# A change to a kernel

A Trainium2 kernel in raw Bass. Each change is traced through the code before it is run; then its result is given, and at the end why.

## The inputs

From the reference program:

~~~python
kernel_name = 'mk_gnn_preln_d2_gnn_r32_db7d26'
~~~

The reference program's inputs, by name, type and shape:

~~~text
x: float32 [96, 1024]
src: int32 [1632]
dst: int32 [1632]
edge_type_5: int32 [1632]
edge_type_8: int32 [1632]
L0_gnn_edge_type_weights: float32 [4]
L0_gnn_wq: float32 [1024, 1024]
L0_gnn_bq: float32 [1024]
L0_gnn_wk: float32 [1024, 1024]
L0_gnn_bk: float32 [1024]
L0_gnn_wv: float32 [1024, 1024]
L0_gnn_bv: float32 [1024]
L0_gnn_wiq: float32 [1024, 1024]
L0_gnn_biq: float32 [1024]
L0_gnn_wik: float32 [1024, 1024]
L0_gnn_bik: float32 [1024]
L0_gnn_wiv: float32 [1024, 1024]
L0_gnn_biv: float32 [1024]
L0_gnn_wo: float32 [1024, 1024]
L0_gnn_bo: float32 [1024]
L1_gnn_weight: float32 [8, 1024, 1024]
L1_gnn_root: float32 [1024, 1024]
L1_gnn_bias: float32 [1024]
L1_gnn_w_gate: float32 [2048, 1024]
L1_gnn_b_gate: float32 [1024]
~~~

## The kernel

This version passes the check below.

~~~python
from contextlib import ExitStack
import numpy as np
import concourse.bass as bass
from concourse import mybir
F32 = mybir.dt.float32
F32R = mybir.dt.float32r
F16 = mybir.dt.float16
I32 = mybir.dt.int32
ALU = mybir.AluOpType
ACT = mybir.ActivationFunctionType
AX = mybir.AxisListType
P = 128
LN_EPS = 1e-5
NO_EDGE = -1e30
WQ, WK, WIQ, WIK, WV, WIV, WO, ROOT, REL0 = range(9)
RELATIONS = 8
WG_X, WG_U = REL0 + RELATIONS, REL0 + RELATIONS + 1
PIECES = 4
SEQUENCE = [WQ, WK, WIQ, WIK, WV, WIV, WO, ROOT, WG_X, *range(REL0, REL0 + RELATIONS), WG_U]
KINDS = [0, 2, 1, 3]
SLOTS = 6
B_Q, B_K, B_IQ, B_IK, B_V, B_IV, B_O, B_U, B_Z = range(9)
TAKEN = [WQ, WK, WIQ, WIK, WV, WIV, WO, REL0 + RELATIONS - 1]
def gnn_kernel(nc, x, weights, biases, edge_columns, edge_rows, type_weights, out):
    N, D = x.shape
    C = D // P
    HALF = D // 2
    CH = C // 2
    R = RELATIONS
    HEADS = 16
    HD = D // HEADS
    HH = HEADS // 2
    HQ = HH // 2
    EP = edge_columns.shape[0]
    EC = edge_columns.shape[1] // 4
    E = EP * EC
    BANK_CHUNKS = EC // 4
    SCALE = float(HD) ** -0.5
    N_PIECES = PIECES * len(SEQUENCE)
    TW = N * CH
    NB = biases.shape[0]
    assert D == 1024 and N % 32 == 0 and N <= P and EC == 16 and EP <= P
    assert weights.shape[0] == N_PIECES
    with ExitStack() as ctx:
        def sb(name, shape, dt=F32):
            return ctx.enter_context(nc.sbuf_tensor(name, shape, dt))
        def sem(name):
            return ctx.enter_context(nc.semaphore(name))
        raw = sb("raw", [P, SLOTS, CH * HALF])
        x_sb = sb("x_sb", [N, D])
        rows = sb("rows", [N, D])
        v2 = sb("v2", [P, D])
        out_rows = sb("out_rows", [N, D])
        hT = sb("hT", [P, C * N])
        qT = sb("qT", [P, C * N])
        kT = sb("kT", [P, C * N])
        q2T = sb("q2T", [P, C * N])
        k2T = sb("k2T", [P, C * N])
        xT = sb("xT", [P, C * N])
        uT = sb("uT", [P, C * N])
        gateT = sb("gateT", [P, C * N])
        baseT = sb("baseT", [P, C * N])
        outT = sb("outT", [P, C * N])
        mean = sb("mean", [P, C, R * N])
        centredT, squareT, h2T = qT, q2T, kT
        chunk_sum = k2T[:, 0:4 * N].rearrange("p (t n) -> p t n", n=N)
        x1_diag, x1_scale = k2T[0:N, 4 * N:5 * N], k2T[:, 5 * N:6 * N]
        inv_width = sb("inv_width", [P, HD])
        rT = uT
        scale_diag, scale_all = k2T[0:N, 0:N], k2T[:, N:2 * N]
        attn = sb("attn", [N, HEADS * N])
        attnT = sb("attnT", [N, HEADS * N])
        msgs = [sb(f"msgs_{s}", [N, D], F32R) for s in ("high", "low")]
        counts = sb("counts", [N, R * N], F32R)
        per_count = sb("per_count", [P, R * N])
        bias_rows = sb("bias_rows", [NB * C, P])
        bias_cols = sb("bias_cols", [P, NB * C])
        ident = sb("ident", [P, P])
        ones = sb("ones", [P, P], F32R)
        pow_args = sb("pow_args", [N, 2])
        stats = sb("stats", [N, 2, 6])
        ones_f = sb("ones_f", [N, P])
        moments = sb("moments", [N, 4])
        row_max = sb("row_max", [N, HEADS])
        row_sum = sb("row_sum", [N, HEADS])
        row_inv = sb("row_inv", [N, HEADS])
        edge_i = sb("edge_i", [EP, 4 * EC], I32)
        edge_f = sb("edge_f", [EP, 4 * EC])
        edge_tmp = sb("edge_tmp", [EP, 6 * EC])
        key_mul = sb("key_mul", [2, EP], F16)
        node_iota = sb("node_iota", [EP, R * N], F16)
        src_hot = sb("src_hot", [EP, EC, N], F16)
        dst_hot = sb("dst_hot", [EP, EC, N], F16)
        base_i = sb("base_i", [EP, EC], I32)
        tw_in = sb("tw_in", [N, 4])
        tw = sb("tw", [N, 16])
        mask = sb("mask", [N, N])
        mask_t = sb("mask_t", [N, 4, N])
        code_i = sb("code_i", [N, N], I32)
        code_f = sb("code_f", [N, N])
        code_m = sb("code_m", [N, 2, N])
        row_i = mean[0:2, :, :].rearrange("p c n -> p (c n)").bitcast(I32)[:, 0:E]
        row_h = out_rows[0:2, :].bitcast(F16)[:, 0:E]
        iota_i = per_count[0:EP, :].bitcast(I32)
        same_key = v2[0:EP, :].bitcast(F16)[:, 0:EC * EP].rearrange("p (c e) -> p c e", e=EP)
        rel_hot = mean[0:EP, :, :].rearrange("p c n -> p (c n)").bitcast(F16)[:, 0:EC * R * N]\
            .rearrange("p (e n) -> p e n", n=R * N)
        acc = [ctx.enter_context(nc.psum_tensor(f"acc{i}", [P, 2, HALF], F32)) for i in range(2)]
        turn = ctx.enter_context(nc.psum_tensor("turn", [P, 2, HALF], F32))
        side = ctx.enter_context(nc.psum_tensor("side", [P, 2, HALF], F32))
        x_landed = [sem(f"x_landed{b}") for b in range(2)]
        bias_landed = sem("bias_landed")
        rows_landed = sem("rows_landed")
        edges_landed = sem("edges_landed")
        types_landed = sem("types_landed")
        raw_landed = [sem(f"raw_landed{s}") for s in range(SLOTS)]
        out_landed = sem("out_landed")
        piece_used = sem("piece_used")
        consts_ready = sem("consts_ready")
        vec = sem("vec")
        pool = sem("pool")
        x_turned = sem("x_turned")
        x_biased = sem("x_biased")
        bias_turned = sem("bias_turned")
        bias_ready = sem("bias_ready")
        moments_ready = sem("moments_ready")
        scale_ready = sem("scale_ready")
        diag_ready = sem("diag_ready")
        scale_shown = sem("scale_shown")
        scale_taken = sem("scale_taken")
        h_scaled = sem("h_scaled")
        normed = sem("normed")
        h_turned = sem("h_turned")
        h_ready = sem("h_ready")
        taken = sem("taken")
        edges_ready = sem("edges_ready")
        row_ready = sem("row_ready")
        iota_made = sem("iota_made")
        iota_ready = sem("iota_ready")
        keys_shown = sem("keys_shown")
        keys_compared = sem("keys_compared")
        same_masked = sem("same_masked")
        dup_found = sem("dup_found")
        code_ready = sem("code_ready")
        src_hot_ready = sem("src_hot_ready")
        dst_equal = sem("dst_equal")
        dst_hot_ready = sem("dst_hot_ready")
        rel_hot_ready = sem("rel_hot_ready")
        codes_shown = sem("codes_shown")
        codes_taken = sem("codes_taken")
        code_decoded = sem("code_decoded")
        type_w_ready = sem("type_w_ready")
        soft = sem("soft")
        mask_ready = sem("mask_ready")
        counted = sem("counted")
        counts_taken = sem("counts_taken")
        totals_shown = sem("totals_shown")
        totals_taken = sem("totals_taken")
        per_count_ready = sem("per_count_ready")
        scores_shown = sem("scores_shown")
        scores_taken = sem("scores_taken")
        max_ready = sem("max_ready")
        shifted = sem("shifted")
        exp_ready = sem("exp_ready")
        inv_ready = sem("inv_ready")
        probs_ready = sem("probs_ready")
        attn_turned = sem("attn_turned")
        attn_taken = sem("attn_taken")
        v2_turned = sem("v2_turned")
        v2_ready = sem("v2_ready")
        mixed = sem("mixed")
        mix_ready = sem("mix_ready")
        rows_turned = sem("rows_turned")
        chunks_summed = sem("chunks_summed")
        mean_shown = sem("mean_shown")
        centred = sem("centred")
        r_ready = sem("r_ready")
        squared = sem("squared")
        squares_summed = sem("squares_summed")
        var_shown = sem("var_shown")
        var_ready = sem("var_ready")
        x1_diag_ready = sem("x1_diag_ready")
        x1_scale_shown = sem("x1_scale_shown")
        h2_ready = sem("h2_ready")
        root_taken = sem("root_taken")
        msgs_high = sem("msgs_high")
        msgs_low = sem("msgs_low")
        sums_shown = sem("sums_shown")
        mean_ready = sem("mean_ready")
        tanh_ready = sem("tanh_ready")
        gate_ready = sem("gate_ready")
        z_taken = sem("z_taken")
        z_shown = sem("z_shown")
        out_made = sem("out_made")
        out_turned = sem("out_turned")
        out_ready = sem("out_ready")
        out_first = sem("out_first")
        def edges(k):
            return edge_f[:, k * EC:(k + 1) * EC]
        src_f, dst_f, type5_f, type8_f = (edges(k) for k in range(4))
        tmp = [edge_tmp[:, k * EC:(k + 1) * EC] for k in range(6)]
        key_f, rel_key_f, code_e, base_f, dup_f, zero_f = tmp
        def first_piece(m):
            return PIECES * SEQUENCE.index(m)
        def done_at(m, b):
            return first_piece(m) + 3 + b
        def taken_at(m, b):
            return 2 * TAKEN.index(m) + b + 1
        def bank(t, b):
            return t[:, b, 0:TW]
        def half(t, b):
            return t[:, b * TW:(b + 1) * TW]
        def cols(t, b):
            return t[:, b * HALF:(b + 1) * HALF]
        def fourth(t, q):
            return t[:, q * D // 4:(q + 1) * D // 4]
        def h_turn(q):
            return (turn, acc[1])[q // 2][:, q % 2, 0:2 * N]
        def by_chunk(ap):
            return ap.rearrange("p (c n) -> p c n", n=N)
        def bias_of(m, b):
            at = m * C + b * CH
            return bias_cols[:, at:at + CH].rearrange("p (c a) -> p c a", a=1).to_broadcast([P, CH, N])
        block = ctx.enter_context(nc.Block())
        @block.sync
        def _(sp):
            def fetch(n):
                where = PIECES * SEQUENCE[n // PIECES] + KINDS[n % PIECES]
                if n >= SLOTS:
                    sp.wait_ge(piece_used, n - SLOTS + 1)
                sp.dma_start(raw[:, n % SLOTS, :], weights[where]).then_inc(raw_landed[n % SLOTS], 16)
            sp.dma_start(cols(x_sb, 0), cols(x, 0)).then_inc(x_landed[0], 16)
            for n in range(N_PIECES):
                fetch(n)
            sp.wait_ge(out_ready, 1)
            sp.dma_start(out[:, D - P:D], out_rows[:, D - P:D]).then_inc(out_landed, 16)
            sp.wait_ge(out_landed, 48)
        @block.gpsimd
        def _(gp):
            own = [0]
            def step(ins):
                own[0] += 1
                ins.then_inc(pool, 1)
                gp.wait_ge(pool, own[0])
            step(gp.memset(ident[:, :], 0.0))
            gp.affine_select(out=ident[:, :], in_=ident[:, :], compare_op=ALU.not_equal, fill=1.0, base=0,
                             pattern=[[-1, P]], channel_multiplier=1).then_inc(consts_ready, 1)
            gp.memset(ones[:, :].bitcast(F32), 1.0).then_inc(consts_ready, 1)
            gp.memset(ones_f[:, :], 1.0).then_inc(consts_ready, 1)
            gp.memset(inv_width[:, :], 1.0 / D).then_inc(consts_ready, 1)
            gp.memset(pow_args[:, 0:1], LN_EPS).then_inc(consts_ready, 1)
            gp.memset(pow_args[:, 1:2], -0.5).then_inc(consts_ready, 1)
            gp.iota(iota_i, [[1, R * N]], base=0, channel_multiplier=0).then_inc(iota_made, 1)
            gp.wait_ge(consts_ready, 6)
            def inverse_root():
                gp.tensor_tensor(moments[:, 3:4], moments[:, 2:3], pow_args[:, 1:2],
                                 ALU.pow).then_inc(scale_ready, 1)
            gp.wait_ge(moments_ready, 1)
            step(gp.tensor_tensor(moments[:, 2:3], moments[:, 1:2], pow_args[:, 0:1], ALU.add))
            inverse_root()
            step(gp.memset(key_mul[:, :], 1.0))
            gp.memset(key_mul[0:1, :], float(N)).then_inc(edges_ready, 1)
            gp.wait_ge(edges_landed, 16)
            step(gp.tensor_copy(edge_f[:, :], edge_i[:, :]))
            step(gp.tensor_scalar(zero_f, src_f, float(N), None, ALU.mult))
            gp.tensor_tensor(key_f, zero_f, dst_f, ALU.add).then_inc(edges_ready, 1)
            step(gp.tensor_scalar(dup_f, type8_f, float(N), None, ALU.mult))
            gp.tensor_tensor(rel_key_f, dup_f, dst_f, ALU.add).then_inc(edges_ready, 1)
            step(gp.tensor_scalar(zero_f, type5_f, 0.0, 4.0, ALU.is_equal, ALU.mult))
            step(gp.tensor_tensor(code_e, type5_f, zero_f, ALU.add))
            step(gp.iota(base_i[:, :], [[8, EC]], base=8, channel_multiplier=0))
            step(gp.tensor_copy(base_f, base_i[:, :]))
            step(gp.tensor_tensor(code_e, code_e, base_f, ALU.add))
            gp.wait_ge(keys_compared, 4)
            gp.affine_select(out=same_key[:, :, :], in_=same_key[:, :, :], compare_op=ALU.is_gt, fill=0.0,
                             base=0, pattern=[[0, EC], [1, EP]], channel_multiplier=-1).then_inc(same_masked, 1)
            gp.wait_ge(dup_found, 1)
            step(gp.tensor_scalar(zero_f, dup_f, 0.0, None, ALU.is_equal))
            gp.tensor_tensor(code_e, code_e, zero_f, ALU.mult).then_inc(code_ready, 1)
            gp.wait_ge(code_decoded, 1)
            gp.wait_ge(type_w_ready, 1)
            step(gp.tensor_scalar(code_m[:, 0, :], code_f[:, :], 0.0, 4.0, ALU.is_equal, ALU.mult))
            step(gp.tensor_tensor(code_m[:, 1, :], code_m[:, 0, :], ident[0:N, 0:N], ALU.mult))
            step(gp.tensor_tensor(code_m[:, 0, :], code_f[:, :], code_m[:, 1, :], ALU.add))
            gp.tensor_scalar(mask[:, :], code_m[:, 0, :], 0.0, NO_EDGE, ALU.is_equal, ALU.mult).then_inc(pool, 1)
            for k in range(4):
                gp.tensor_scalar(mask_t[:, k, :], code_m[:, 0, :], float(k + 1), tw[:, 12 + k:13 + k],
                                 ALU.is_equal, ALU.mult).then_inc(pool, 1)
            own[0] += 5
            gp.wait_ge(pool, own[0])
            for k in range(3):
                step(gp.tensor_tensor(mask[:, :], mask[:, :], mask_t[:, k, :], ALU.add))
            gp.tensor_tensor(mask[:, :], mask[:, :], mask_t[:, 3, :], ALU.add).then_inc(mask_ready, 1)
            gp.wait_ge(var_ready, 1)
            inverse_root()
        @block.scalar
        def _(act):
            act.dma_start(cols(x_sb, 1), cols(x, 1)).then_inc(x_landed[1], 16)
            act.dma_start(bias_rows[:, :], biases.rearrange("m (c p) -> (m c) p", p=P)).then_inc(bias_landed, 16)
            act.dma_start(row_i, edge_rows).then_inc(rows_landed, 16)
            act.dma_start(edge_i[:, :], edge_columns).then_inc(edges_landed, 16)
            act.dma_start(tw_in[:, :], type_weights.to_broadcast([N, 4])).then_inc(types_landed, 16)
            act.wait_ge(bias_turned, 1)
            act.activation(bias_cols[:, :], acc[1][:, 1, 0:NB * C], ACT.Copy).then_inc(bias_ready, 1)
            for q in range(4):
                act.wait_ge(h_turned, q + 1)
                act.activation(rT[:, 2 * q * N:2 * (q + 1) * N], h_turn(q), ACT.Copy).then_inc(h_ready, 1)
            act.wait_ge(rows_landed, 16)
            act.activation(row_h, row_i, ACT.Copy).then_inc(row_ready, 1)
            act.wait_ge(iota_made, 1)
            act.activation(node_iota[:, :], iota_i, ACT.Copy).then_inc(iota_ready, 1)
            act.wait_ge(types_landed, 16)
            act.activation(tw[:, 0:4], tw_in[:, :], ACT.Abs).then_inc(soft, 1)
            act.activation(tw[:, 8:12], tw_in[:, :], ACT.Relu).then_inc(soft, 1)
            act.wait_ge(soft, 2)
            act.activation(tw[:, 4:8], tw[:, 0:4], ACT.Exp, scale=-1.0).then_inc(soft, 1)
            act.wait_ge(soft, 3)
            act.activation(tw[:, 0:4], tw[:, 4:8], ACT.Ln, bias=1.0).then_inc(soft, 1)
            def exponentials(h):
                act.wait_ge(shifted, h + 1)
                span = attn[:, h * HH * N:(h + 1) * HH * N]
                act.activation(span, span, ACT.Exp).then_inc(exp_ready, 1)
            def take_attn(h):
                act.wait_ge(attn_turned, h + 1)
                act.activation(attnT[:, h * HH * N:(h + 1) * HH * N].rearrange("p (b m) -> p b m", b=2),
                               (side, turn)[h][0:N, :, 0:HQ * N], ACT.Copy).then_inc(attn_taken, 1)
            def take_v2(b):
                act.wait_ge(v2_turned, b + 1)
                act.activation(cols(v2, b)[0:N, :], turn[0:N, b, :], ACT.Copy).then_inc(v2_ready, 1)
            def take_mix(b):
                act.wait_ge(mixed, b + 1)
                act.activation(half(hT, b), bank(turn, b), ACT.Copy).then_inc(mix_ready, 1)
            exponentials(0)
            exponentials(1)
            take_attn(0)
            take_attn(1)
            take_v2(0)
            take_v2(1)
            take_mix(0)
            take_mix(1)
            for b in range(2):
                act.wait_ge(centred, b + 1)
                act.activation(half(hT, b), half(centredT, b), ACT.Relu).then_inc(r_ready, 1)
            for b in range(2):
                act.activation(half(squareT, b), half(centredT, b), ACT.Square).then_inc(squared, 1)
            act.wait_ge(counted, EC)
            for b in range(2):
                act.activation(half(counts, b), side[0:N, b, 0:TW], ACT.Copy).then_inc(counts_taken, 1)
            act.wait_ge(totals_shown, 1)
            act.activation(per_count[:, :].rearrange("p (b n) -> p b n", b=2), side[:, :, 0:TW],
                           ACT.Copy).then_inc(totals_taken, 1)
            for b in range(2):
                act.wait_ge(rows_turned, b + 1)
                act.activation(cols(msgs[0], b), turn[0:N, b, :], ACT.Copy).then_inc(msgs_high, 1)
            for b in range(2):
                act.wait_ge(taken, taken_at(TAKEN[-1], b))
                act.activation(half(gateT, b), half(uT, b), ACT.Tanh).then_inc(tanh_ready, 1)
            act.wait_ge(out_turned, 1)
            act.activation(cols(out_rows, 0), turn[0:N, 0, :], ACT.Copy).then_inc(out_first, 1)
            act.wait_ge(out_first, 1)
            act.dma_start(cols(out, 0), cols(out_rows, 0)).then_inc(out_landed, 16)
            act.wait_ge(out_turned, 2)
            act.activation(out_rows[:, HALF:D - P], turn[0:N, 1, 0:3 * P], ACT.Copy).then_inc(out_first, 1)
            act.wait_ge(out_first, 2)
            act.dma_start(out[:, HALF:D - P], out_rows[:, HALF:D - P]).then_inc(out_landed, 16)
            act.wait_ge(out_landed, 48)
        @block.vector
        def _(dve):
            own = [0]
            def step(ins):
                own[0] += 1
                ins.then_inc(vec, 1)
                dve.wait_ge(vec, own[0])
            def take(m, b, dst, bias):
                dve.wait_ge(piece_used, done_at(m, b))
                a = acc[1 if SEQUENCE.index(m) % 2 or m >= ROOT else 0]
                dve.tensor_tensor(by_chunk(half(dst, b)), by_chunk(bank(a, b)), bias_of(bias, b),
                                  ALU.add).then_inc(taken, 1)
            def take_both(m, dst, bias):
                for b in range(2):
                    take(m, b, dst, bias)
            def aggregate():
                own[0] += 2
                dve.wait_ge(vec, own[0])
                return dve.bn_aggr(moments[:, 0:2], stats[:, :, :])
            for b in range(2):
                dve.wait_ge(x_landed[b], 16)
                dve.bn_stats(stats[:, b, :], cols(x_sb, b)).then_inc(vec, 1)
            aggregate().then_inc(moments_ready, 1)
            dve.wait_ge(moments_ready, 1)
            for q in range(4):
                dve.tensor_scalar(fourth(rows, q), fourth(x_sb, q), moments[:, 0:1], 0.0,
                                  ALU.subtract, ALU.max).then_inc(normed, 1)
            dve.wait_ge(scale_ready, 1)
            dve.tensor_scalar(scale_diag[:, :], ident[0:N, 0:N], moments[:, 3:4], None,
                              ALU.mult).then_inc(diag_ready, 1)
            dve.wait_ge(bias_ready, 1)
            for b in range(2):
                dve.wait_ge(x_turned, b + 1)
                dve.tensor_tensor(by_chunk(half(xT, b)), by_chunk(bank(side, b)), bias_of(B_O, b),
                                  ALU.add).then_inc(x_biased, 1)
            def compare_keys(r):
                dve.wait_ge(keys_shown, r + 1)
                if r == 0:
                    dve.wait_ge(edges_ready, 2)
                shown = (turn, side)[r]
                for b in range(2):
                    c = (2 * r + b) * BANK_CHUNKS
                    key = key_f[:, c:c + BANK_CHUNKS].rearrange("p (c a) -> p c a", a=1)
                    dve.tensor_tensor(same_key[:, c:c + BANK_CHUNKS, :],
                                      shown[0:EP, b, 0:BANK_CHUNKS * EP].rearrange("p (c e) -> p c e", e=EP),
                                      key.to_broadcast([EP, BANK_CHUNKS, EP]),
                                      ALU.is_equal).then_inc(keys_compared, 1)
            def one_hot(dst, node, done):
                dve.tensor_tensor(dst[:, :, :],
                                  node_iota[:, 0:N].rearrange("p (a n) -> p a n", a=1).to_broadcast([EP, EC, N]),
                                  node.rearrange("p (c a) -> p c a", a=1).to_broadcast([EP, EC, N]),
                                  ALU.is_equal).then_inc(done, 1)
            compare_keys(0)
            compare_keys(1)
            dve.wait_ge(scale_shown, 1)
            dve.tensor_copy(scale_all[:, :], acc[1][:, 0, 0:N]).then_inc(scale_taken, 1)
            dve.wait_ge(scale_taken, 1)
            scale_of_chunks = scale_all[:, :].rearrange("p (a n) -> p a n", a=1).to_broadcast([P, CH, N])
            dve.wait_ge(h_ready, 4)
            for b in range(2):
                dve.tensor_tensor(by_chunk(half(hT, b)), by_chunk(half(rT, b)), scale_of_chunks,
                                  ALU.mult).then_inc(h_scaled, 1)
            def take_scaled(m, b, dst, bias):
                dve.wait_ge(piece_used, done_at(m, b))
                step(dve.tensor_tensor(by_chunk(half(dst, b)), by_chunk(bank(acc[0], b)), scale_of_chunks, ALU.mult))
                dve.tensor_tensor(by_chunk(half(dst, b)), by_chunk(half(dst, b)), bias_of(bias, b),
                                  ALU.add).then_inc(taken, 1)
            dve.wait_ge(iota_ready, 1)
            one_hot(src_hot, src_f, src_hot_ready)
            one_hot(dst_hot, dst_f, dst_equal)
            take_scaled(WQ, 0, qT, B_Q)
            dve.wait_ge(same_masked, 1)
            dve.tensor_reduce(dup_f, same_key[:, :, :], AX.X, ALU.max).then_inc(dup_found, 1)
            take_scaled(WQ, 1, qT, B_Q)
            dve.wait_ge(code_ready, 1)
            dve.wait_ge(dst_equal, 1)
            dve.tensor_tensor(dst_hot[:, :, :], dst_hot[:, :, :],
                              code_e.rearrange("p (c a) -> p c a", a=1).to_broadcast([EP, EC, N]),
                              ALU.mult).then_inc(dst_hot_ready, 1)
            take_both(WK, kT, B_K)
            def take_codes(r):
                dve.wait_ge(codes_shown, r + 1)
                dve.tensor_reduce(code_m[:, r, :],
                                  (side, turn)[r][0:N, :, 0:TW].rearrange("p b (c d) -> p d b c", d=N), AX.XY,
                                  ALU.max).then_inc(codes_taken, 1)
            def rel_one_hot(c):
                dve.tensor_scalar(rel_hot[:, c, :], node_iota[:, :], rel_key_f[:, c:c + 1], None,
                                  ALU.is_equal).then_inc(rel_hot_ready, 1)
            take_codes(0)
            take_codes(1)
            dve.wait_ge(codes_taken, 2)
            step(dve.tensor_tensor(code_i[:, :], code_m[:, 0, :], code_m[:, 1, :], ALU.max))
            step(dve.tensor_scalar(code_i[:, :], code_i[:, :], 7, None, ALU.bitwise_and))
            dve.tensor_copy(code_f[:, :], code_i[:, :]).then_inc(code_decoded, 1)
            dve.wait_ge(soft, 4)
            dve.tensor_tensor(tw[:, 12:16], tw[:, 0:4], tw[:, 8:12], ALU.add).then_inc(type_w_ready, 1)
            dve.wait_ge(edges_ready, 3)
            for c in range(EC // 2):
                rel_one_hot(c)
            take_both(WIQ, q2T, B_IQ)
            for c in range(EC // 2, EC):
                rel_one_hot(c)
            take_both(WIK, k2T, B_IK)
            def head_rows(h):
                return attn[:, h * HH * N:(h + 1) * HH * N].rearrange("p (j m) -> p j m", m=N)
            def spread(t, h):
                return t[:, h * HH:(h + 1) * HH].rearrange("p (j a) -> p j a", a=1).to_broadcast([N, HH, N])
            def take_scores(h):
                dve.wait_ge(scores_shown, h + 1)
                for b in range(2):
                    at = (2 * h + b) * HQ * N
                    dve.scalar_tensor_tensor(
                        out=attn[:, at:at + HQ * N].rearrange("p (j m) -> p j m", m=N),
                        in0=(side, turn)[h][0:N, b, 0:HQ * N].rearrange("p (j m) -> p j m", m=N), scalar=SCALE,
                        in1=mask[:, :].rearrange("p (a m) -> p a m", a=1).to_broadcast([N, HQ, N]),
                        op0=ALU.mult, op1=ALU.add).then_inc(scores_taken, 1)
                dve.wait_ge(scores_taken, 2 * h + 2)
                dve.tensor_reduce(row_max[:, h * HH:(h + 1) * HH], head_rows(h), AX.X,
                                  ALU.max).then_inc(max_ready, 1)
                dve.wait_ge(max_ready, h + 1)
                dve.tensor_tensor(head_rows(h), head_rows(h), spread(row_max, h),
                                  ALU.subtract).then_inc(shifted, 1)
            def divide_by_sums(h):
                dve.wait_ge(exp_ready, h + 1)
                span = slice(h * HH, (h + 1) * HH)
                step(dve.tensor_reduce(row_sum[:, span], head_rows(h), AX.X, ALU.add))
                dve.reciprocal(row_inv[:, span], row_sum[:, span]).then_inc(inv_ready, 1)
                dve.wait_ge(inv_ready, h + 1)
                dve.tensor_tensor(head_rows(h), head_rows(h), spread(row_inv, h), ALU.mult).then_inc(probs_ready, 1)
            dve.wait_ge(mask_ready, 1)
            take_scores(0)
            take_scores(1)
            take(WV, 0, qT, B_V)
            divide_by_sums(0)
            take(WV, 1, qT, B_V)
            divide_by_sums(1)
            take_both(WIV, kT, B_IV)
            def sum_chunks(to, src, done):
                dve.tensor_reduce(chunk_sum[:, to, :], src.rearrange("p (c n) -> p n c", n=N), AX.X,
                                  ALU.add).then_inc(done, 1)
            sum_chunks(0, xT, vec)
            own[0] += 1
            for b in range(2):
                dve.wait_ge(piece_used, done_at(WO, b))
                if b == 0:
                    sum_chunks(1, bank(acc[0], b), vec)
                    own[0] += 1
                    dve.wait_ge(vec, own[0])
                    dve.tensor_tensor(chunk_sum[:, 0, :], chunk_sum[:, 0, :], chunk_sum[:, 1, :],
                                      ALU.add).then_inc(chunks_summed, 1)
                else:
                    sum_chunks(2, bank(acc[0], b), chunks_summed)
                dve.tensor_tensor(half(xT, b), bank(acc[0], b), half(xT, b), ALU.add).then_inc(taken, 1)
            dve.wait_ge(taken, taken_at(WO, 1))
            dve.wait_ge(mean_shown, 1)
            for b in range(2):
                dve.tensor_tensor(by_chunk(half(centredT, b)), by_chunk(half(xT, b)),
                                  turn[:, 0, 0:N].rearrange("p (a n) -> p a n", a=1).to_broadcast([P, CH, N]),
                                  ALU.subtract).then_inc(centred, 1)
            dve.wait_ge(squared, 2)
            sum_chunks(3, squareT, squares_summed)
            dve.wait_ge(var_shown, 1)
            dve.tensor_scalar(moments[:, 2:3], turn[0:N, 1, 0:1], LN_EPS, None, ALU.add).then_inc(var_ready, 1)
            dve.wait_ge(scale_ready, 2)
            dve.tensor_scalar(x1_diag[:, :], ident[0:N, 0:N], moments[:, 3:4], None,
                              ALU.mult).then_inc(x1_diag_ready, 1)
            dve.wait_ge(x1_scale_shown, 1)
            step(dve.tensor_copy(x1_scale[:, :], turn[:, 1, 0:N]))
            x1_scales = x1_scale[:, :].rearrange("p (a n) -> p a n", a=1).to_broadcast([P, CH, N])
            dve.wait_ge(r_ready, 2)
            for b in range(2):
                dve.tensor_tensor(by_chunk(half(h2T, b)), by_chunk(half(hT, b)), x1_scales,
                                  ALU.mult).then_inc(h2_ready, 1)
            dve.wait_ge(totals_taken, 1)
            step(dve.tensor_scalar(per_count[:, :], per_count[:, :], 1.0, None, ALU.max))
            def invert_counts(q):
                span = per_count[:, q * 2 * N:(q + 1) * 2 * N]
                dve.reciprocal(span, span).then_inc(per_count_ready, 1)
            def take_root(b):
                dve.wait_ge(piece_used, done_at(ROOT, b))
                step(dve.tensor_tensor(by_chunk(half(uT, b)), by_chunk(bank(acc[1], b)), x1_scales, ALU.mult))
                dve.tensor_tensor(by_chunk(half(uT, b)), by_chunk(half(uT, b)), bias_of(B_U, b),
                                  ALU.add).then_inc(root_taken, 1)
            invert_counts(0)
            for b in range(2):
                dve.wait_ge(msgs_high, b + 1)
                dve.tensor_tensor(cols(msgs[1], b), turn[0:N, b, :], cols(msgs[0], b).bitcast(F32),
                                  ALU.subtract).then_inc(msgs_low, 1)
            take_root(0)
            invert_counts(1)
            take_root(1)
            invert_counts(2)
            invert_counts(3)
            dve.wait_ge(per_count_ready, 4)
            def take_sums(c):
                dve.wait_ge(sums_shown, c + 1)
                for b in range(2):
                    dve.tensor_tensor(mean[:, c, b * TW:(b + 1) * TW], bank((turn, side)[c % 2], b),
                                      half(per_count, b), ALU.mult).then_inc(mean_ready, 1)
            for c in range(C):
                take_sums(c)
            for b in range(2):
                dve.wait_ge(piece_used, done_at(WG_X, b))
                dve.tensor_tensor(by_chunk(half(outT, b)), by_chunk(bank(acc[0], b)), bias_of(B_Z, b),
                                  ALU.add).then_inc(z_taken, 1)
            for b in range(2):
                dve.tensor_tensor(half(baseT, b), half(xT, b), half(h2T, b), ALU.add).then_inc(vec, 1)
            own[0] += 2
            dve.wait_ge(root_taken, 2)
            for b in range(2):
                dve.wait_ge(piece_used, done_at(TAKEN[-1], b))
                dve.tensor_tensor(half(uT, b), bank(acc[1], b), half(uT, b), ALU.add).then_inc(taken, 1)
            dve.wait_ge(z_taken, 2)
            for b in range(2):
                dve.wait_ge(tanh_ready, b + 1)
                step(dve.tensor_tensor(half(gateT, b), half(gateT, b), half(h2T, b), ALU.subtract))
                step(dve.tensor_tensor(half(outT, b), half(gateT, b), half(outT, b), ALU.mult))
                step(dve.tensor_tensor(half(baseT, b), half(baseT, b), half(outT, b), ALU.add))
            def make_out(z, first, chunks):
                span = slice(first * N, (first + chunks) * N)
                step(dve.tensor_tensor(outT[:, span], z, gateT[:, span], ALU.mult))
                dve.tensor_tensor(outT[:, span], outT[:, span], baseT[:, span], ALU.add).then_inc(out_made, 1)
            dve.wait_ge(piece_used, done_at(WG_U, 0))
            make_out(bank(acc[0], 0), 0, CH)
            dve.wait_ge(z_shown, 1)
            make_out(acc[0][:, 1, 0:2 * N], CH, 2)
            dve.wait_ge(z_shown, 2)
            make_out(side[:, 0, 0:N], CH + 2, 1)
            dve.wait_ge(z_shown, 3)
            make_out(side[:, 1, 0:N], CH + 3, 1)
            dve.wait_ge(out_turned, 3)
            dve.tensor_copy(out_rows[:, D - P:D], acc[1][0:N, 0, 0:P]).then_inc(out_ready, 1)
        @block.tensor
        def _(pe):
            def piece(n, moving, a, opens=True, closes=True):
                s, kind = n % SLOTS, KINDS[n % PIECES]
                b, k0 = kind // 2, CH * (kind % 2)
                pe.wait_ge(raw_landed[s], 16 * (n // SLOTS + 1))
                for c in range(CH):
                    for k in range(CH):
                        for g in range(2):
                            at = k * HALF + c * P + g * HD
                            mm = pe.matmul(a[g * HD:(g + 1) * HD, b, c * N:(c + 1) * N], raw[:, s, at:at + HD],
                                           moving(k0 + k), start=opens and k0 == 0 and c == 0 and k == 0,
                                           stop=closes and k0 > 0 and c == CH - 1 and k == CH - 1)
                mm.then_inc(piece_used, 1)
            def of(t):
                return lambda k: t[:, k * N:(k + 1) * N]
            def turn_rows(dst, b, src, done):
                for c in range(CH):
                    t = pe.transpose(dst[:, b, c * N:(c + 1) * N],
                                     src[:, (b * CH + c) * P:(b * CH + c + 1) * P], ident[0:N, 0:N])
                t.then_inc(done, 1)
            def turn_columns(dst, b, src, done):
                for c in range(CH):
                    t = pe.transpose(dst[0:N, b, c * P:(c + 1) * P],
                                     src[:, (b * CH + c) * N:(b * CH + c + 1) * N], ident[:, :])
                t.then_inc(done, 1)
            def show_keys(r):
                if r == 0:
                    pe.wait_ge(edges_ready, 1)
                    pe.wait_ge(row_ready, 1)
                else:
                    pe.wait_ge(x_biased, 2)
                w = BANK_CHUNKS * EP
                for b in range(2):
                    mm = pe.matmul((turn, side)[r][0:EP, b, 0:w], key_mul[:, :],
                                   row_h[:, (2 * r + b) * w:(2 * r + b + 1) * w], start=True, stop=True)
                mm.then_inc(keys_shown, 1)
            def show_codes(r):
                if r == 0:
                    pe.wait_ge(keys_compared, 4)
                    pe.wait_ge(src_hot_ready, 1)
                    pe.wait_ge(dst_hot_ready, 1)
                for j in range(EC // 2):
                    c = r * EC // 2 + j
                    mm = pe.matmul((side, turn)[r][0:N, j // CH, (j % CH) * N:(j % CH + 1) * N], src_hot[:, c, :],
                                   dst_hot[:, c, :], start=True, stop=True)
                mm.then_inc(codes_shown, 1)
            def count(c):
                if c == 0:
                    pe.wait_ge(attn_taken, 1)
                    pe.wait_ge(rel_hot_ready, EC)
                for b in range(2):
                    mm = pe.matmul(side[0:N, b, 0:TW], src_hot[:, c, :], rel_hot[:, c, b * TW:(b + 1) * TW],
                                   start=c == 0, stop=c == EC - 1)
                mm.then_inc(counted, 1)
            def show_scores(h):
                pe.wait_ge(taken, taken_at(WIK, h))
                if h == 0:
                    pe.wait_ge(codes_taken, 2)
                for j in range(HQ):
                    for odd in range(2):
                        rows_ = slice(odd * HD, (odd + 1) * HD)
                        at = slice((h * HQ + j) * N, (h * HQ + j + 1) * N)
                        mm = pe.matmul((side, turn)[h][0:N, odd, j * N:(j + 1) * N], q2T[rows_, at], k2T[rows_, at],
                                       start=True, stop=True)
                mm.then_inc(scores_shown, 1)
            def turn_attn(h):
                pe.wait_ge(probs_ready, h + 1)
                for j in range(HH):
                    t = pe.transpose((side, turn)[h][0:N, j // HQ, (j % HQ) * N:(j % HQ + 1) * N],
                                     attn[:, (h * HH + j) * N:(h * HH + j + 1) * N], ident[0:N, 0:N])
                t.then_inc(attn_turned, 1)
            def turn_v2(b):
                pe.wait_ge(taken, taken_at(WIV, b))
                if b == 0:
                    pe.wait_ge(attn_taken, 2)
                turn_columns(turn, b, kT, v2_turned)
            def mix_values(h):
                pe.wait_ge(v2_ready, h + 1)
                for j in range(HQ):
                    for odd in range(2):
                        head = h * HH + 2 * j + odd
                        at = (h * HH + odd * HQ + j) * N
                        mm = pe.matmul(turn[odd * HD:(odd + 1) * HD, h, j * N:(j + 1) * N],
                                       v2[0:N, head * HD:(head + 1) * HD], attnT[:, at:at + N],
                                       start=True, stop=True)
                mm.then_inc(mixed, 1)
            pe.wait_ge(consts_ready, 1)
            for b in range(2):
                pe.wait_ge(x_landed[b], 16)
                turn_rows(side, b, x_sb, x_turned)
            pe.wait_ge(bias_landed, 16)
            pe.transpose(acc[1][:, 1, 0:NB * C], bias_rows[:, :], ident[0:NB * C, 0:NB * C]).then_inc(bias_turned, 1)
            for q in range(4):
                pe.wait_ge(normed, q + 1)
                if q == 3:
                    pe.wait_ge(bias_ready, 1)
                for c in range(2):
                    t = pe.transpose(h_turn(q)[:, c * N:(c + 1) * N], rows[:, (2 * q + c) * P:(2 * q + c + 1) * P],
                                     ident[0:N, 0:N])
                t.then_inc(h_turned, 1)
            n = first_piece(WQ)
            pe.wait_ge(h_ready, 2)
            piece(n, of(rT), acc[0])
            show_keys(0)
            show_keys(1)
            pe.wait_ge(diag_ready, 1)
            pe.wait_ge(h_ready, 4)
            pe.matmul(acc[1][:, 0, 0:N], ones_f[:, :], scale_diag[:, :], start=True, stop=True).then_inc(scale_shown, 1)
            piece(n + 1, of(rT), acc[0])
            piece(n + 2, of(rT), acc[0])
            piece(n + 3, of(rT), acc[0])
            n = first_piece(WK)
            pe.wait_ge(h_scaled, 2)
            pe.wait_ge(scale_taken, 1)
            for j in range(PIECES):
                piece(n + j, of(hT), acc[1])
            show_codes(0)
            show_codes(1)
            n = first_piece(WIQ)
            pe.wait_ge(taken, taken_at(WQ, 0))
            piece(n, of(qT), acc[0])
            pe.wait_ge(taken, taken_at(WQ, 1))
            piece(n + 1, of(qT), acc[0])
            piece(n + 2, of(qT), acc[0])
            piece(n + 3, of(qT), acc[0])
            n = first_piece(WIK)
            pe.wait_ge(taken, taken_at(WK, 0))
            piece(n, of(kT), acc[1])
            pe.wait_ge(taken, taken_at(WK, 1))
            piece(n + 1, of(kT), acc[1])
            piece(n + 2, of(kT), acc[1])
            piece(n + 3, of(kT), acc[1])
            n = first_piece(WV)
            pe.wait_ge(taken, taken_at(WIQ, 1))
            piece(n, of(hT), acc[0])
            show_scores(0)
            show_scores(1)
            piece(n + 1, of(hT), acc[0])
            piece(n + 2, of(hT), acc[0])
            piece(n + 3, of(hT), acc[0])
            n = first_piece(WIV)
            pe.wait_ge(taken, taken_at(WV, 0))
            piece(n, of(qT), acc[1])
            piece(n + 1, of(qT), acc[1])
            turn_attn(0)
            turn_attn(1)
            pe.wait_ge(taken, taken_at(WV, 1))
            piece(n + 2, of(qT), acc[1])
            piece(n + 3, of(qT), acc[1])
            turn_v2(0)
            for c in range(0, 3):
                count(c)
            turn_v2(1)
            mix_values(0)
            for c in range(3, 5):
                count(c)
            n = first_piece(WO)
            pe.wait_ge(mix_ready, 1)
            piece(n, of(hT), acc[0])
            mix_values(1)
            piece(n + 1, of(hT), acc[0])
            pe.wait_ge(mix_ready, 2)
            piece(n + 2, of(hT), acc[0])
            piece(n + 3, of(hT), acc[0])
            def average(to, part, first, last):
                for g in range(2):
                    mm = pe.matmul(to[g * HD:(g + 1) * HD, :], inv_width[:, :], chunk_sum[:, part, :], start=first,
                                   stop=last)
                return mm
            pe.wait_ge(chunks_summed, 1)
            average(turn[:, 0, 0:N], 0, True, False)
            count(5)
            pe.wait_ge(chunks_summed, 2)
            average(turn[:, 0, 0:N], 2, False, True).then_inc(mean_shown, 1)
            for c in range(6, EC):
                count(c)
            def sum_messages(c):
                if c == 0:
                    pe.wait_ge(msgs_low, 2)
                    pe.wait_ge(counts_taken, 2)
                elif c == 1:
                    pe.wait_ge(totals_taken, 1)
                else:
                    pe.wait_ge(mean_ready, 2 * (c - 1))
                for s in range(2):
                    for b in range(2):
                        mm = pe.matmul(bank((turn, side)[c % 2], b), msgs[s][:, c * P:(c + 1) * P], half(counts, b),
                                       start=s == 0, stop=s == 1)
                mm.then_inc(sums_shown, 1)
            n = first_piece(ROOT)
            pe.wait_ge(r_ready, 1)
            piece(n, of(hT), acc[1])
            pe.wait_ge(squares_summed, 1)
            pe.matmul(turn[0:N, 1, 0:1], chunk_sum[:, 3, :], inv_width[:, 0:1], start=True,
                      stop=True).then_inc(var_shown, 1)
            piece(n + 1, of(hT), acc[1])
            pe.wait_ge(x1_diag_ready, 1)
            pe.matmul(turn[:, 1, 0:N], ones_f[:, :], x1_diag[:, :], start=True, stop=True).then_inc(x1_scale_shown, 1)
            pe.wait_ge(counts_taken, 2)
            for b in range(2):
                mm = pe.matmul(bank(side, b), ones[0:N, :], half(counts, b), start=True, stop=True)
            mm.then_inc(totals_shown, 1)
            pe.wait_ge(r_ready, 2)
            piece(n + 2, of(hT), acc[1])
            for b in range(2):
                pe.wait_ge(h2_ready, b + 1)
                turn_columns(turn, b, h2T, rows_turned)
            piece(n + 3, of(hT), acc[1])
            n = first_piece(WG_X)
            for j in range(PIECES):
                piece(n + j, of(h2T), acc[0])
                sum_messages(2 * j)
                sum_messages(2 * j + 1)
            def of_mean(r):
                return lambda k: mean[:, k, r * N:(r + 1) * N]
            for r in range(R):
                n = first_piece(REL0 + r)
                for j in range(PIECES):
                    if r == 0 and j < 2:
                        pe.wait_ge(root_taken, j + 1)
                    if r == 0 and j % 2 == 0:
                        pe.wait_ge(mean_ready, C if j == 0 else 2 * C)
                    piece(n + j, of_mean(r), acc[1], opens=r == 0, closes=r == R - 1)
            def gate_piece(n):
                s, kind = n % SLOTS, KINDS[n % PIECES]
                b, k0 = kind // 2, CH * (kind % 2)
                pe.wait_ge(raw_landed[s], 16 * (n // SLOTS + 1))
                for c in range(CH):
                    alone = b == 1 and c >= 2
                    z = side[:, c - 2, 0:N] if alone else acc[0][:, b, c * N:(c + 1) * N]
                    for k in range(CH):
                        for g in range(2):
                            at = k * HALF + c * P + g * HD
                            mm = pe.matmul(z[g * HD:(g + 1) * HD, :], raw[:, s, at:at + HD], of(uT)(k0 + k),
                                           start=k0 == 0 and k == 0 and (c == 0 or alone),
                                           stop=k0 > 0 and k == CH - 1 and (alone or c == (CH - 1, 1)[b]))
                    if b == 1 and k0 > 0 and c > 0:
                        mm.then_inc(z_shown, 1)
                if not (b == 1 and k0 > 0):
                    mm.then_inc(piece_used, 1)
            n = first_piece(WG_U)
            for j in range(PIECES):
                if j % 2 == 0:
                    pe.wait_ge(taken, taken_at(TAKEN[-1], j // 2))
                if j < 2:
                    pe.wait_ge(z_taken, j + 1)
                gate_piece(n + j)
            pe.wait_ge(out_made, 1)
            turn_columns(turn, 0, outT, out_turned)
            pe.wait_ge(out_made, 3)
            for c in range(3):
                t = pe.transpose(turn[0:N, 1, c * P:(c + 1) * P], outT[:, (CH + c) * N:(CH + c + 1) * N], ident[:, :])
            t.then_inc(out_turned, 1)
            pe.wait_ge(out_made, 4)
            pe.transpose(acc[1][0:N, 0, 0:P], outT[:, (C - 1) * N:C * N], ident[:, :]).then_inc(out_turned, 1)
def kernel(**inputs):
    import concourse.bacc as _bacc
    from concourse.bass_utils import run_bass_kernel_spmd as _run
    a = {k: np.asarray(v) for k, v in inputs.items()}
    gate = a["L1_gnn_w_gate"]
    D = gate.shape[1]
    mats = [a[f"L0_gnn_{n}"].T for n in ("wq", "wk", "wiq", "wik", "wv", "wiv", "wo")]
    mats += [a["L1_gnn_root"], *a["L1_gnn_weight"], gate[D:], gate[:D]]
    w = np.stack(mats).reshape(len(mats), 2, D // P // 2, P, 2, D // 2)
    w = w.transpose(0, 4, 1, 3, 2, 5).reshape(len(mats) * PIECES, P, -1)
    names = ["L0_gnn_bq", "L0_gnn_bk", "L0_gnn_biq", "L0_gnn_bik", "L0_gnn_bv", "L0_gnn_biv", "L0_gnn_bo",
             "L1_gnn_bias", "L1_gnn_b_gate"]
    E = a["src"].shape[0]
    chunks = 16
    edge_columns = np.concatenate([a[n].reshape(chunks, E // chunks).T
                                   for n in ("src", "dst", "edge_type_5", "edge_type_8")], axis=1)
    arrays = {
        "x": a["x"],
        "weights": w,
        "biases": np.stack([a[n] for n in names]),
        "edge_columns": edge_columns,
        "edge_rows": np.stack([a["src"], a["dst"]]),
        "type_weights": a["L0_gnn_edge_type_weights"].reshape(1, -1),
    }
    arrays = {f"in_{k}": np.ascontiguousarray(v) for k, v in arrays.items()}
    nc = _bacc.Bacc("TRN2", target_bir_lowering=False, num_devices=1)
    args = [nc.dram_tensor(k, v.shape, mybir.dt.from_np(v.dtype), kind="ExternalInput").ap()
            for k, v in arrays.items()]
    out = nc.dram_tensor("out", a["x"].shape, F32, kind="ExternalOutput").ap()
    gnn_kernel(nc, *args, out)
    r = _run(nc, [arrays], core_ids=[0])
    return r.results[0]["out"]
~~~

## The check

Each version is built for the chip and then run in the instruction-level simulator with its race detector on. The run must end, and the outputs must be finite and agree with the reference within bounds. A version can fail by a data race, a semaphore race, a deadlock, NaN or inf, wrong values, a read of memory that it has not written, or a refusal by the build. The simulator fills memory that was never written with NaN and refuses most reads of bytes that still belong to an earlier tile.

## Change 1, to the kernel above

~~~diff
--- before.py
+++ after.py
@@ -195,6 +195,7 @@
         out_turned = sem("out_turned")
         out_ready = sem("out_ready")
         out_first = sem("out_first")
+        out_last = sem("out_last")
         def edges(k):
             return edge_f[:, k * EC:(k + 1) * EC]
         src_f, dst_f, type5_f, type8_f = (edges(k) for k in range(4))
@@ -232,7 +233,9 @@
             sp.dma_start(cols(x_sb, 0), cols(x, 0)).then_inc(x_landed[0], 16)
             for n in range(N_PIECES):
                 fetch(n)
-            sp.wait_ge(out_ready, 1)
+            sp.wait_ge(out_first, 2)
+            sp.dma_start(cols(out, 0), cols(out_rows, 0)).then_inc(out_landed, 16)
+            sp.wait_ge(out_last, 1)
             sp.dma_start(out[:, D - P:D], out_rows[:, D - P:D]).then_inc(out_landed, 16)
             sp.wait_ge(out_landed, 48)
         @block.gpsimd
@@ -356,12 +359,10 @@
                 act.wait_ge(taken, taken_at(TAKEN[-1], b))
                 act.activation(half(gateT, b), half(uT, b), ACT.Tanh).then_inc(tanh_ready, 1)
             act.wait_ge(out_turned, 1)
-            act.activation(cols(out_rows, 0), turn[0:N, 0, :], ACT.Copy).then_inc(out_first, 1)
-            act.wait_ge(out_first, 1)
-            act.dma_start(cols(out, 0), cols(out_rows, 0)).then_inc(out_landed, 16)
+            act.activation(fourth(out_rows, 0), turn[0:N, 0, 0:D // 4], ACT.Copy).then_inc(out_first, 1)
             act.wait_ge(out_turned, 2)
-            act.activation(out_rows[:, HALF:D - P], turn[0:N, 1, 0:3 * P], ACT.Copy).then_inc(out_first, 1)
-            act.wait_ge(out_first, 2)
+            act.activation(out_rows[:, HALF:D - P], turn[0:N, 1, 0:3 * P], ACT.Copy).then_inc(out_ready, 1)
+            act.wait_ge(out_ready, 1)
             act.dma_start(out[:, HALF:D - P], out_rows[:, HALF:D - P]).then_inc(out_landed, 16)
             act.wait_ge(out_landed, 48)
         @block.vector
@@ -594,8 +595,10 @@
             make_out(side[:, 0, 0:N], CH + 2, 1)
             dve.wait_ge(z_shown, 3)
             make_out(side[:, 1, 0:N], CH + 3, 1)
+            dve.wait_ge(out_turned, 1)
+            dve.tensor_copy(fourth(out_rows, 1), acc[1][0:N, 1, 0:D // 4]).then_inc(out_first, 1)
             dve.wait_ge(out_turned, 3)
-            dve.tensor_copy(out_rows[:, D - P:D], acc[1][0:N, 0, 0:P]).then_inc(out_ready, 1)
+            dve.tensor_copy(out_rows[:, D - P:D], acc[1][0:N, 0, 0:P]).then_inc(out_last, 1)
         @block.tensor
         def _(pe):
             def piece(n, moving, a, opens=True, closes=True):
@@ -845,7 +848,10 @@
                     pe.wait_ge(z_taken, j + 1)
                 gate_piece(n + j)
             pe.wait_ge(out_made, 1)
-            turn_columns(turn, 0, outT, out_turned)
+            for c in range(CH):
+                t = pe.transpose((turn[0:N, 0, :], acc[1][0:N, 1, :])[c // 2][:, (c % 2) * P:(c % 2 + 1) * P],
+                                 outT[:, c * N:(c + 1) * N], ident[:, :])
+            t.then_inc(out_turned, 1)
             pe.wait_ge(out_made, 3)
             for c in range(3):
                 t = pe.transpose(turn[0:N, 1, c * P:(c + 1) * P], outT[:, (CH + c) * N:(CH + c + 1) * N], ident[:, :])
~~~

### Trace

1. The diff, hunk by hunk.
- Semaphores: `out_last` is added.
- SP tail: the wait on `out_ready` becomes `out_first` at 2. SP now issues the store of output columns 0:512, waits `out_last` at 1, then stores 896:1024.
- ACT tail: the copy of 512 columns shrinks to `fourth(out_rows, 0)` from `turn` bank 0. ACT's store of columns 0:512 goes, with its wait `out_first` 1. The copy of 512:896 now increments `out_ready`, and ACT waits on that.
- DVE tail: a wait `out_turned` 1 and a copy from `acc[1]` bank 1 into `fourth(out_rows, 1)` are added, incrementing `out_first`. The final copy increments `out_last`.
- PE tail: the four transposes of the first half split over `turn` bank 0 and `acc[1]` bank 1.

2. Addresses of the new transposes, with D = 1024, P = 128, CH = 4.
- c=0 writes `turn[0:N, 0, 0:128]` from `outT[:, 0:N]`.
- c=1 writes `turn[0:N, 0, 128:256]`.
- c=2 selects element 1 of the tuple and writes `acc[1][0:N, 1, 0:128]` from `outT[:, 2N:3N]`.
- c=3 writes `acc[1][0:N, 1, 128:256]` from `outT[:, 3N:4N]`.

ACT reads `turn[0:N, 0, 0:D // 4]`, columns 0:256, which are chunks 0 and 1, and writes `out_rows` 0:256. DVE reads `acc[1][0:N, 1, 0:D // 4]`, chunks 2 and 3, and writes `out_rows` 256:512. Each of chunks 0 to 3 lands at output columns 128c. No column of bank data is read without being written.

3. Is slicing a tuple element in this way legal? `turn[0:N, 0, :]` drops the bank index and is an [N, 512] view; the next index takes 128 columns. The output starts at partition 0, is fp32, and stays in one bank. The identity is `ident[:, :]`, [128, 128], against an [128, N] input, giving [N, 128]. DVE and ACT may both read PSUM, and their destinations are fp32 in SBUF. Each DVE or ACT copy has one PSUM input. The operands are legal.

4. Who last used `acc[1]` bank 1 before c=2 writes it? The relation pieces accumulate there, ending with `closes=r == R - 1`. DVE reads it in `dve.tensor_tensor(half(uT, b), bank(acc[1], b), half(uT, b), ALU.add).then_inc(taken, 1)` at b=1. That is `taken_at(TAKEN[-1], 1)` = 2*7+1+1 = 16. PE waits for 16 in the gate loop at j=2, through `pe.wait_ge(taken, taken_at(TAKEN[-1], j // 2))`. The tail transposes follow on PE, so the old data has been consumed.

Could the bank still be in use for z? `gate_piece` writes `acc[0]` for most chunks and `side` for the two with `alone`. `make_out` reads only `acc[0]` and `side`. `acc[1]` bank 1 is idle at this point.

5. Are leftover accumulation bits a danger for the new transposes into `acc[1]` bank 1? The relation groups there ended at piece REL0+7, and nothing accumulates afterwards. A transpose into a reused bank must overwrite. The same call form writes `acc[1][0:N, 0, 0:P]`, a bank with the same sequence of relation groups (opened at r=0, closed at r=7), and `turn` banks after `sum_messages`. Bank 1 carries the same state as bank 0: its last piece with kind 3 sets stop at c=3, k=3 for both g. The two transposes use disjoint columns, and neither is an addend to the other. No open group remains.

6. `turn` bank 0: the last earlier reader is `take_sums`, even c, the final one being c=6. PE waited `mean_ready` at `2 * C` = 16 at r=0, j=2, which covers all eight calls. The write is ordered.

7. PE to readers. `t.then_inc(out_turned, 1)` is on c=3 only. Does it cover c=0 and c=1, in another bank? The Trainium skill's TensorE page says MATMULs start and complete in program order, and an engine-attached increment fires on completion. ACT at `out_turned` 1 therefore sees chunks 0 and 1, and DVE sees 2 and 3. A transpose is a MATMUL with the transpose mode on.

8. Bank collisions after `out_turned` reaches 1. The Trainium skill's PSUM page makes two engines on one bank and quadrant an error.
- ACT reads `turn` bank 0 while PE writes `turn` bank 1 (c 0 to 2 of the second half): different banks.
- DVE reads `acc[1]` bank 1 while PE may write `acc[1]` bank 0 for the last chunk: different banks.
- ACT reads `turn` bank 1 only after `out_turned` 2; no later PE write targets it.
- DVE reads `acc[1]` bank 0 after `out_turned` 3.

Does ACT share a bank with DVE? ACT uses `turn` only, DVE uses `acc[1]`. No pair meets.

9. Deadlock at the tail. DVE finishes issuing four `make_out` calls before the new wait. PE's first half needs `out_made` 1, its second 3, its third 4; all four increments come ahead of the DVE wait. PE waits on no `out_first`, `out_ready` or `out_last`. `z_shown` 1, 2, 3 come from PE's last gate piece, before any `out_made` wait. `out_turned` therefore reaches 1, 2, 3 and DVE proceeds. SP at `out_first` 2 needs ACT's copy and DVE's copy, neither of which waits on SP at this point, since all pieces were fetched. No cycle.

10. `out_first` now has two producers on two engines. Can its wait be met by the wrong increment? The increments total 2: `fourth(out_rows, 0)` on ACT and `fourth(out_rows, 1)` on DVE. The only remaining wait is SP's 2, needing both in either order. ACT's old waits at 1 and 2 are both removed, and its second copy no longer increments this semaphore. An early satisfaction is impossible.

`out_ready`: one increment (ACT, columns 512:896), one wait (ACT). It protects ACT's own store, which reads exactly that span. `out_last`: one increment (DVE), one wait (SP), protecting 896:1024.

11. `out_landed`: two stores from SP, one from ACT, 16 each, 48 in all. Both engines wait for 48, the whole total, so mixing in-flight DMAs cannot fill the count early. Output spans 0:512, 512:896, 896:1024 are disjoint and complete.

12. `row_h` aliases `out_rows[0:2, :]` as fp16, so DVE's new write at 256:512 can overlap bytes PE read in `show_keys`. PE's reads end at `keys_shown` 2, and DVE waits `keys_shown` 1 and 2 in `compare_keys`. ACT's original write of `row_h` precedes `row_ready`, which PE waited on before those matmuls. ACT's later write follows `out_turned` 1, issued by PE after them. The SP load of `x_sb` touches another buffer. Both hazards close.

13. `outT` for the first half: `make_out` writes chunks 0:4 and increments `out_made`; PE waits 1. Later `make_out` calls touch `outT` from 4N upward, disjoint from these reads. One further semaphore adds a single entry to under a hundred declared, against the 256 on the core, of which some are reserved.

14. No fault survives. The riskiest new access is the pair of transposes into `acc[1]` bank 1, closed by PE's wait for `taken` 16 and, on the reading side, by `dve.wait_ge(out_turned, 1)`. The shared `out_first` is closed by its wait for the full total of 2. The forecast is a pass with the same values.

Verdict before the run: it passes the check (chance of passing: 96 in 100).

### Result

The version passed the check. It also gave the right result on a Trainium2 chip.

## Why change 1 passed

A near version failed with a data race:

~~~text
PsumBankConflict: PSUM bank conflict (core 0): Activation READ(turn) and the earlier DVE READ(turn) both use PSUM bank 4, partitions 0-31, and nothing orders them: the earlier instruction is DVE instruction #133 and engine Activation is only synchronized with DVE instructions through #126.
Prior Instruction I-572 : DVE TensorCopy wait:S[out_turned]>=1 out=[dt.float32@out_rows_set+256:[[1024, 96], [1, 256]]] in=[dt.float32@turn_set+256:[[1024, 96], [1, 256]]]  update:S[out_first]++1
[cut]
~~~

From that version to this one:

~~~diff
--- before.py
+++ after.py
@@ -597,5 +597,5 @@
             make_out(side[:, 1, 0:N], CH + 3, 1)
             dve.wait_ge(out_turned, 1)
-            dve.tensor_copy(fourth(out_rows, 1), turn[0:N, 0, D // 4:HALF]).then_inc(out_first, 1)
+            dve.tensor_copy(fourth(out_rows, 1), acc[1][0:N, 1, 0:D // 4]).then_inc(out_first, 1)
             dve.wait_ge(out_turned, 3)
             dve.tensor_copy(out_rows[:, D - P:D], acc[1][0:N, 0, 0:P]).then_inc(out_last, 1)
@@ -849,5 +849,8 @@
                 gate_piece(n + j)
             pe.wait_ge(out_made, 1)
-            turn_columns(turn, 0, outT, out_turned)
+            for c in range(CH):
+                t = pe.transpose((turn[0:N, 0, :], acc[1][0:N, 1, :])[c // 2][:, (c % 2) * P:(c % 2 + 1) * P],
+                                 outT[:, c * N:(c + 1) * N], ident[:, :])
+            t.then_inc(out_turned, 1)
             pe.wait_ge(out_made, 3)
             for c in range(3):
~~~

The place most likely to break is the split evacuation of the first output half. After one increment of `out_turned`, Activation and DVE both copy PSUM to `out_rows`, and nothing orders the two copies against each other.

The near version kept all four transposes in `turn` bank 0. DVE read `turn[0:N, 0, D // 4:HALF]` while Activation read columns 0 to 255 of the same bank. The message names this pair: Activation READ(turn) and DVE READ(turn), bank 4, partitions 0-31, with Activation synchronized with DVE only through #126 while the read is #133. Disjoint columns do not help. The PSUM page gives the rule: two engines on one bank and quadrant collide, reads against reads included.

This version sends chunks 2 and 3 to `acc[1]` bank 1 through the tuple indexed by `c // 2`, and DVE reads `acc[1][0:N, 1, 0:D // 4]`. Activation then touches only `turn` in the tail.

The new bank is free: PE waited for `taken` at 16, after DVE's last read of `bank(acc[1], 1)`. PE's later tail writes go to `turn` bank 1 and `acc[1]` bank 0. One increment on c=3 covers both banks, since the TensorE page says matmuls complete in program order. SP's store waits for `out_first` 2, the total of both copies.

The trace in hindsight. The forecast was right. Step 8 decided it: it found that Activation and DVE share no bank after `out_turned` reaches 1, which is exactly what the near version lacked. Step 4 closed the other new risk, with `taken_at(TAKEN[-1], 1)` = 2*7+1+1 = 16. Step 10's reading of `out_first`, two producers and one wait for the total of 2, fits the clean simulator run. The simulator pass supports the operand form in step 3 and the reuse of `acc[1]` bank 1 in step 5. The chip run is separate evidence that the result is right there.

To carry over. When a PSUM evacuation is split between two engines, check that their unordered reads lie in different banks, or at least different quadrants, rather than just different columns. Then check who last used any bank brought in for the split.
